# A change to a kernel

A Trainium2 kernel in raw Bass. Each change is traced through the code before it is run; then its result is given, and at the end why.

## The inputs

From the reference program:

~~~python
kernel_name = 'mk_adaln_d1_jaxref_r8_5e3a0b'
~~~

The reference program's inputs, by name, type and shape:

~~~text
L0_attn_x: float32 [4, 1024, 128]
L0_attn_W_q: float32 [128, 128]
L0_attn_W_k: float32 [128, 128]
L0_attn_W_v: float32 [128, 128]
L0_attn_W_o: float32 [128, 128]
L0_ffn_sg: float32 [352, 128]
L0_ffn_su: float32 [352, 128]
L0_ffn_sd: float32 [128, 352]
L0_ffn_rg: float32 [7, 352, 128]
L0_ffn_ru: float32 [7, 352, 128]
L0_ffn_rd: float32 [7, 128, 352]
L0_ffn_wr: float32 [7, 128]
L0_ffn_rb: float32 [7]
L0_c: float32 [4, 128]
L0_wmod: float32 [128, 768]
~~~

## The kernel

This version passes the check below. Parts that the changes do not touch are left out, as marked.

~~~python
from contextlib import ExitStack
import numpy as np
import concourse.bass as bass
from concourse import mybir
F32 = mybir.dt.float32
BF16 = mybir.dt.bfloat16
I32 = mybir.dt.int32
F32R = mybir.dt.float32r
ALU = mybir.AluOpType
ACT = mybir.ActivationFunctionType
AX = mybir.AxisListType
B, S, D = 4, 1024, 128
NH, DK = 16, 8
HQ = 4
NG = NH // HQ
NQ = B * NG
T = 128
TB = S // T
NT = B * TB
CH = 512
NP = 3
RUNS = ((0, NP), (0, 2), (0, 1))
KR = sum(b - a for a, b in RUNS) * DK
HG = 64
KS = HG - NP
HC = HQ // 2
VW = 32
NE, NI = 7, 352
EX = NE + 1
IC = [(0, 128), (128, 128), (256, 96)]
EPS = 1e-5
# ... lines 32 to 37 stand in the diff
GT = NT // GRP
GC = GB * S // CH
NC = GRP * GC
STG = (TOP * GB * S + NE * (T - 1)) // T
ST = GRP * STG
RW = D + 2 * NE
SB = 4
SU = 3 * SB
CST, _at = {}, 0
for _name, _w in (("before", T), ("ones", T), ("steps", GT), ("tiles", STG), ("token", NT), ("pad", RW), ("spare", ST)):
# ... lines 48 to 50 left out
STEPS = [(c, k, max(0, k - CG * c) * T) for c in range(S // CH) for k in range(CG * (c + 1))]
NS = len(STEPS)
HEAD_BANKS = [
    [(0, 0, T, True), (2, 0, 3 * T, True)],
    [(1, 0, 2 * T, True), (5, CH, 2 * T, True)],
    [(3, 0, CH, True)],
    [(4, CH, T, True), (6, CH, 3 * T, True)],
    [(7, CH, CH, True)],
] + [[(q, 0, CH, False)] for q in range(CG, TB)]
assert TB == 2 * CG == 8 and sum(w for bank in HEAD_BANKS for _, _, w, _ in bank) == T * TB * (TB + 1) // 2
# ... lines 61 to 75 stand in the diff
            total += STEP_COST + CH - q0
            slots.append((total, s * SLOTS + j))
    plan, at = [], 0
    for k, (_, group, kind, h, what) in enumerate(near + far):
        slot = next((x for end, x in slots if at < end * whole / total), NS * SLOTS - 1)
        if near and k == len(near) + min(3, len(far)):
            plan.append((slot, "shift", n + 1, None, None))
        plan.append((slot, kind, group, h, what))
        at += piece_cost(kind, what)
    if near and not far:
        plan.append((8 * SLOTS, "shift", n + 1, None, None))
    units = {NQ - 2: range(4), NQ - 1: range(4, 2 * (B - 1))}.get(n, ())
    if units:
        order = [("turn", units[0])]
        for u in units[1:]:
            order += [("turn", u), ("project", u - 1)]
        order.append(("project", units[-1]))
        first = 3 * SLOTS if n == NQ - 2 else 2
        plan += [(first + k * (NS * SLOTS - first - 2) // len(order), kind, n, None, u)
                 for k, (kind, u) in enumerate(order)]
    out = []
    for x in range(NS * SLOTS):
        if x == 3 * SLOTS and n:
            out.append((x, "norm", n - 1, None, 1))
        if x == 7 * SLOTS:
            out.append((x, "norm", n, None, 0))
# ... lines 102 to 124 stand in the diff
    with ctx:
        def sb(name, shape, dt=F32, at=None):
            return (at or ctx).enter_context(nc.sbuf_tensor(name, shape, dt))
        def sem(name):
            return ctx.enter_context(nc.semaphore(name))
# ... lines 130 to 155 left out
        oT = sb("oT", [D, 2, CH])
        wr = sb("wr", [D, NE])
        hT = sb("hT", [D, 2, CH])
        att = ExitStack()
        v_all = sb("v_all", [T, NQ, TB, HQ * DK], at=att)
# ... lines 161 to 168 stand in the diff
        leftmax = [sb(f"leftmax{m}", [T, HQ, TB - CG], at=att) for m in range(3)]
        mparts = [sb(f"mparts{m}", [HQ * TB, NP, T], BF16, at=att) for m in range(3)]
        mrest = sb("mrest", [HQ * TB, T], at=att)
        mneg = sb("mneg", [HQ * TB, T], at=att)
        junk = sb("junk", [T, RING, CH], at=att)
        outT = sb("outT", [128, 2, CH], at=att)
        recip = sb("recip", [T, CG, HQ], at=att)
        pre = ExitStack()
        wq = sb("wq", [D, 2, D], at=pre)
        wk = sb("wk", [D, 2, D], at=pre)
        wv = sb("wv", [D, D], at=pre)
        c_t = sb("c_t", [D, B], at=pre)
        c_s = sb("c_s", [D, B], at=pre)
        c_b = sb("c_b", [D, B, 128], at=pre)
        wmod = sb("wmod", [D, 6, D], at=pre)
# ... lines 184 to 190 stand in the diff
        ws_lo = sb("ws_lo", [D, 2, NI], F32R, at=att)
        w_raw = sb("w_raw", [D, 2, 2, NI], at=att)
        wds = sb("wds", [128, len(IC), D], at=att)
        wds_gated = sb("wds_gated", [128, B, len(IC), D], at=att)
        gtmp = outT
        att.close()
        moe = ctx
        rows = sb("rows", [T, NT, RW], at=moe)
# ... lines 199 to 237 left out
        ps = ctx.enter_context(nc.psum_tensor("ps", [128, 8, CH], F32))
# ... lines 239 to 243 left out
        s_ones = sem("s_ones")
# ... lines 245 to 268 left out
        s_sum = sem("s_sum")
# ... lines 270 to 273 left out
        s_v_free = sem("s_v_free")
        s_parts = sem("s_parts")
        s_spill = [sem(f"s_spill{m}") for m in range(2)]
        s_qk_in = [sem(f"s_qk_in{m}") for m in range(3)]
# ... lines 278 to 283 stand in the diff
        s_mparts = sem("s_mparts")
        s_m_in = [sem(f"s_m_in{m}") for m in range(3)]
        s_scores = sem("s_scores")
        s_exp = sem("s_exp")
# ... lines 288 to 355 left out
            return i + r // 3
        def ring_bank(x):
            return 5 + x % RING
        def ring_written(eng, x):
# ... lines 360 to 366 stand in the diff
                body((n - 1) // 3, (n - 1) % 3 + 1)
        def slot_steps(eng, first, last, body):
            for s in range(first, last + 1):
                body(0, s)
# ... lines 371 to 375 left out
        FIRST_PART = (slice(0, TB), slice(TB, NT))
# ... lines 377 to 382 left out
        def needs(eng, semaphore, value):
            if not (isinstance(value, int) and value <= 0):
                eng.wait_ge(semaphore, value)
        @block.sync
        def _(sp):
            sp.dma_start(c_t[:], c_d).then_inc(s_c, 16)
            xv = x_d.rearrange("(t p) d -> p t d", p=T)
            for b in range(B):
                sp.dma_start(xs[:, b * TB:(b + 1) * TB, :], xv[:, b * TB:(b + 1) * TB, :]).then_inc(s_x[b], 16)
            for dst, src in ((wo[:], wo_d), (tri[:], tri_d), (wr[:], wr_d),
                             (rb[:], rb_d[0:1, :].to_broadcast((128, NE))), (cst[:], cst_d)):
                sp.dma_start(dst, src).then_inc(s_in, 16)
# ... lines 395 to 408 stand in the diff
                k = ks_d[n].rearrange("p (d j g) s -> g (p d) j s", j=HC, g=2)
                for g in range(2):
                    at = g * HG
                    for first, stop in RUNS:
# ... lines 413 to 419 stand in the diff
            def load_shift(i, r):
                m = r % 3
                sp.wait_ge(s_mparts, quad(i, r) + 1)
                for g in range(2):
                    for p in range(NP):
                        row = g * HG + KS + p
                        sp.dma_start(qa[m][row:row + 1, :].rearrange("o (a t) -> o a t", t=T),
                                     mparts[m][g * HC * TB:(g + 1) * HC * TB, p, :]).then_inc(s_m_in[m], 16)
            UNIT = 16 * 2 * NP
            for b in range(B):
                spill(b)
                if b < 2:
                    sp.wait_ge(s_spill[b % 2], UNIT)
                    load_quad(0, b)
            for m in range(2):
                sp.wait_ge(s_spill[m], B // 2 * UNIT)
            load_shift(0, 0)
            sp.dma_start(w_raw[:, 0, 0, :], sw_g_d[0, :, :]).then_inc(s_ws_in, 16)
            sp.dma_start(w_raw[:, 0, 1, :], sw_u_d[0, :, :]).then_inc(s_ws_in, 16)
            for c, (i0, w) in enumerate(IC):
                sp.dma_start(wds[0:w, c, :], sw_d_d[0, i0:i0 + w, :]).then_inc(s_wds, 16)
            def body(i, r):
                n = quad(i, r)
                if not (isinstance(i, int) and n + 2 >= NQ):
                    if not (isinstance(i, int) and n == 0):
                        sp.wait_ge(s_scores, n * (2 * NS))
# ... lines 446 to 448 left out
                if isinstance(i, int) and n == NQ - 2:
                    pad0, _ = CST["pad"]
                    sp.wait_ge(s_in, 16 * 5)
                    sp.dma_start(slot_d.rearrange("(t p) c -> p t c", p=T),
                                 cst[:, pad0:pad0 + RW].unsqueeze(1).to_broadcast((T, ST, RW))).then_inc(s_pad_out, 16)
            quads(sp, body)
            def load_expert(e):
                if e == 0:
                    sp.wait_ge(s_ws_lo, 1)
                elif e >= 2:
                    sp.wait_ge(s_wlo, e - 1)
                sp.dma_start(w_raw[:, e % 2, 0, :], sw_g_d[1 + e, :, :]).then_inc(s_wraw[e % 2], 16)
# ... lines 461 to 467 stand in the diff
                load_expert(e)
            sp.wait_ge(s_scatter[0], 16 * TOP * GT)
            def load_rows(i, r):
                at = tile(i, r, -SB - 1)
                if at:
                    t, j, times = at
                    needs(sp, s_rowT, t - SB + 1)
                    needs(sp, s_meta, t - SB + 1)
                    sp.dma_start(srow[:, j, :], slot_d[bass.ds(t * T, T), :]).then_inc(s_srow[j], 16)
            stop = (ST - SB - 1) // SU
            second = (STG - SB - 1) // SU
# ... lines 479 to 483 left out
            sp.wait_ge(s_scatter[1], 16 * TOP * GT)
# ... lines 485 to 489 left out
            def read_results(g):
                for j in range(SB):
                    sp.wait_ge(s_y_out[j], 16 * ((STG * (g + 1) + SB - 1 - j) // SB))
                for n in range(g * GC, (g + 1) * GC):
                    for k in range(TOP):
                        sp.dma_start(y_in[k][:, n * CG:(n + 1) * CG, :], yv[k, :, n * CG:(n + 1) * CG, :]).then_inc(s_y_in[n], 16)
            def store(g):
                for n in range(g * GC, (g + 1) * GC):
                    sp.wait_ge(s_res, n + 1)
                    sp.dma_start(ov[:, n * CG:(n + 1) * CG, :], xs[:, n * CG:(n + 1) * CG, :]).then_inc(s_out, 16)
# ... lines 500 to 505 left out
            sp.wait_ge(s_out, 16 * NC)
        @block.gpsimd
        def _(pool):
# ... lines 509 to 511 left out
            for m in range(3):
                nc.gpsimd.memset(v4[m][:, :, :, DK:DK + 1], 1.0).then_inc(s_vzero, 1)
            pool.wait_ge(s_vzero, 6)
            def values(i, r):
                m = r % 3
                nc.gpsimd.tensor_copy(v4[m][:, :, :, 0:DK],
                                      v_all[:, bass.ds(quad(i, r), 1), :, :].rearrange("p n k (h d) -> p (n k) h d", h=HQ)
                                      ).then_inc(s_v4, 1)
            for n in range(2 * B):
                b, cols = n // 2, slice(n % 2 * CH, (n % 2 + 1) * CH)
                for w in range(2):
                    pool.wait_ge(s_mid, n * 2 + w + 1)
# ... lines 524 to 529 stand in the diff
                pool.wait_ge(s_raw, 4)
                pool.wait_ge(s_in, 16 * 5)
                for k, g in enumerate((gate_a, gate_b)):
                    row = g[:].rearrange("p b d -> p (b d)")
                    sign, mag = gtmp[:, 0, :], gtmp[:, 1, :]
                    nc.gpsimd.tensor_scalar(sign, row, 0.0, 2.0, ALU.is_ge, ALU.mult).then_inc(s_gsign, 1)
                    pool.wait_ge(s_gsign, 2 * k + 1)
                    nc.gpsimd.tensor_scalar(sign, sign, -1.0, None, ALU.add).then_inc(s_gsign, 1)
                    pool.wait_ge(s_gsign, 2 * k + 2)
                    nc.gpsimd.tensor_tensor(mag, row, sign, ALU.mult).then_inc(s_gmag, 1)
# ... lines 540 to 542 left out
                    nc.gpsimd.tensor_tensor(row, sign, mag, ALU.mult).then_inc(s_gates, 1)
                    pool.wait_ge(s_gates, k + 1)
                nc.gpsimd.tensor_scalar(mod2_rows[:, 1, :, :], mod2_rows[:, 1, :, :], 1.0, None, ALU.add).then_inc(s_gates, 1)
                nc.gpsimd.tensor_tensor(wo_gated[:], wo[:].unsqueeze(1).to_broadcast((D, B, D)), gate_a[:], ALU.mult).then_inc(s_wo, 1)
                pool.wait_ge(s_gates, 3)
            def shared_weights(n):
                if n == 0:
                    pool.wait_ge(s_ws_hi, 1)
                    nc.gpsimd.tensor_tensor(ws_lo[:], w_raw[:, 0, :, :], ws_hi[:].bitcast(F32), ALU.subtract).then_inc(s_ws_lo, 1)
# ... lines 552 to 556 left out
            def shift_parts(n):
                part = [mparts[n % 3][:, p, :] for p in range(NP)]
                pool.wait_ge(s_shift_free, n + 1)
                nc.gpsimd.tensor_tensor(mrest[:], mneg[:], part[0], ALU.subtract).then_inc(s_mrest, 1)
# ... lines 561 to 563 left out
                nc.gpsimd.tensor_tensor(part[2], mrest[:], part[1], ALU.subtract).then_inc(s_mparts, 1)
                pool.wait_ge(s_mparts, n + 1)
            def body(i, r):
# ... lines 567 to 571 left out
                for s, (c, k, q0) in enumerate(STEPS):
# ... lines 573 to 581 left out
                    nc.gpsimd.affine_select(out=p, in_=p, compare_op=ALU.is_ge, fill=0.0, base=0,
                                            pattern=[[0, HQ], [1, T]], channel_multiplier=-1).then_inc(s_mask, 1)
# ... lines 584 to 586 left out
            def scatter(k, t):
                nc.gpsimd.indirect_dma_start(slot_d, bass.IndirectOffsetOnAxis(ap=slot[:, k, t:t + 1], axis=0),
                                             rows[:, t, :], None).then_inc(s_scatter[t // GT], 16)
            def modulate_rows(n):
# ... lines 591 to 597 left out
                nc.gpsimd.tensor_tensor(rows[:, ts, 0:D], rows[:, ts, 0:D],
                                        mod2_rows[:, 0, b:b + 1, :].to_broadcast((T, CG, D)), ALU.add).then_inc(s_rows, 1)
# ... lines 600 to 617 left out
            def slot_step(i, r):
                at = tile(i, r, -2)
                if at:
# ... lines 621 to 626 left out
                    nc.gpsimd.tensor_tensor(s_dest[:, d:d + 1], srow[:, j, bass.ds(D + NE + e, 1)].bitcast(I32),
                                            cst[:, bass.ds(CST["spare"][0] + t, 1)].bitcast(I32), ALU.add).then_inc(s_meta, 1)
# ... lines 629 to 647 left out
            for n in range(GC, NC):
                ts = slice(n * CG, (n + 1) * CG)
                pool.wait_ge(s_y_in[n], 16 * TOP)
                nc.gpsimd.tensor_tensor(y_in[0][:, ts, :], y_in[0][:, ts, :], y_in[1][:, ts, :], ALU.add).then_inc(s_y_sum, 1)
        @block.scalar
        def _(act):
# ... lines 654 to 666 left out
            def normalise1(n):
                act.wait_ge(s_rstd, 1)
                for t in range(n * CG, (n + 1) * CG):
                    last = nc.scalar.activation(xn[:, t, :], xs[:, t, :], ACT.Identity, scale=rstd[:, t:t + 1],
                                                bias=nbias[:, t:t + 1])
                last.then_inc(s_xn, 1)
            def modulate(n):
                b, u = n // 2, n % 2
                act.wait_ge(s_tp, n + 1)
                act.sem_inc(s_seen_act, 1)
                nc.scalar.activation(hT[:, u, :], ps[:, u, :], ACT.Identity, scale=mod1[:, 0, b:b + 1],
                                     bias=mod1[:, 1, b:b + 1]).then_inc(s_hT, 1)
            def project(n):
                b, u, cols = n // 2, n % 2, slice(n % 2 * CH, (n % 2 + 1) * CH)
# ... lines 681 to 689 stand in the diff
                    v_all[:, b * NG:(b + 1) * NG, u * CG:(u + 1) * CG, :].rearrange("p g j e -> p j g e"),
                    ps[:, 6 + u, :].rearrange("p (j g e) -> p j g e", j=CG, g=NG), ACT.Copy).then_inc(s_v_free, 1)
            modulate(0)
            modulate(1)
# ... lines 694 to 701 left out
            for bank, dst in enumerate((gate_a[:], gate_b[:], mod2_rows[:, 0, :, :], mod2_rows[:, 1, :, :])):
                nc.scalar.activation(dst, ps[:, bank, :].rearrange("p (b d) -> p b d", b=B), ACT.Copy).then_inc(s_raw, 1)
            def shift_out(n):
                x = RING_INDEX["shift", n, None, None]
                neg = ps[0:HQ * TB, ring_bank(x), 0:T]
                ring_written(act, x)
                if n:
# ... lines 709 to 714 stand in the diff
                if n:
                    ring_written(act, RING_INDEX["norm", n - 1, None, c])
                nc.scalar.activation(outT[:, c, :], ps[:, 4, :], ACT.Copy).then_inc(s_outT, 1)
            def body(i, r):
                n = quad(i, r)
                first = isinstance(i, int) and n == 0
                for s, (c, k, q0) in enumerate(STEPS):
                    if not (first and s < 4):
                        act.wait_ge(s_pv, n * NS + s - 3)
                    for h in range(2):
# ... lines 725 to 730 stand in the diff
                        copy_out(i, r - 1, 1)
                    if s == 5:
                        copy_out(i, r, 0)
# ... lines 734 to 740 stand in the diff
                act.wait_ge(s_var2, g + 1)
                nc.scalar.activation(rstd[:, ts], rstd[:, ts], ACT.Sqrt).then_inc(s_std2, 1)
            def normalise(n):
                act.wait_ge(s_rstd2, 1 if n * CG < PART[0].stop else 2)
                for t in range(n * CG, (n + 1) * CG):
                    last = nc.scalar.activation(rows[:, t, 0:D], xs[:, t, :], ACT.Identity, scale=rstd[:, t:t + 1],
                                                bias=nbias[:, t:t + 1])
                last.then_inc(s_xn2, 1)
            def modulate2(n):
                b, u = n * CG // TB, n % 2
# ... lines 751 to 756 left out
                nc.scalar.activation(h2_hi[:, n * CH:(n + 1) * CH], ps[:, TURN[u], :], ACT.Identity,
                                     scale=mod2[:, 0, b:b + 1], bias=mod2[:, 1, b:b + 1]).then_inc(s_h2_hi, 1)
            def first_part(e):
                act.wait_ge(s_wraw[e % 2], 32 * (e // 2 + 1))
                nc.scalar.activation(w_hi[:, e, :, :], w_raw[:, e % 2, :, :], ACT.Copy).then_inc(s_whi, 1)
# ... lines 762 to 773 left out
            for u in range(2):
                act.wait_ge(s_ot, u + 1)
                nc.scalar.activation(oT[:, u, :], ps[:, u, :], ACT.Copy).then_inc(s_oT, 1)
# ... lines 777 to 809 left out
            def slot_step(i, r):
                at = tile(i, r, -1)
                if at:
                    t, j, _ = at
# ... lines 814 to 816 left out
                    nc.scalar.activation(h_hi[:, t2, :], ps[:, 0, 0:T], ACT.Copy).then_inc(s_h_hi, 1)
                at = tile(i, r, 0)
                if at:
                    t, j, _ = at
# ... lines 821 to 825 left out
                if at:
# ... lines 827 to 832 left out
                    nc.scalar.activation(y_s[:, j, :], ps[:, 6, 0:D], ACT.Copy, scale=s_weight[:, bass.ds(t, 1)]).then_inc(s_y, 1)
                at = tile(i, r, 1)
                if at:
                    t, j, _ = at
# ... lines 837 to 841 left out
                    nc.scalar.activation(hidT[0:w, t2, 2, :], ps[0:w, 5, 2 * T:3 * T], ACT.Copy).then_inc(s_hidT, 1)
            slot_steps(act, -1, ST + 1, slot_step)
        @block.vector
        def _(dve):
# ... lines 846 to 857 left out
            def variance(ts, done):
# ... lines 859 to 866 left out
                V.scalar_tensor_tensor(rstd[:, ts], part_a[:, ts], 0.25, part_b[:, ts], ALU.mult, ALU.add).then_inc(done, 1)
# ... lines 868 to 897 left out
            V.scalar_tensor_tensor(nbias[:, TB:NT], mean[:, TB:NT], -1.0, rstd[:, TB:NT], ALU.mult, ALU.mult).then_inc(s_rstd, 1)
            dve.wait_ge(s_rope, 32)
            for n in range(2 * B):
                b, u, cols = n // 2, n % 2, slice(n % 2 * CH, (n % 2 + 1) * CH)
                if b >= 2 and u == 0:
                    dve.wait_ge(s_spill[b % 2], 16 * 2 * NP)
                ra = [rot[:, u, w, 0, :] for w in range(2)]
                rb_ = [rot[:, u, w, 1, :] for w in range(2)]
                def products(w):
# ... lines 907 to 909 left out
                    V.tensor_tensor(ra[w], ps[:, 2 + 2 * w, :], cos[:, cols], ALU.mult)
                    V.tensor_tensor(rb_[w], ps[:, 3 + 2 * w, :], sin[:, cols], ALU.mult).then_inc(s_prod, 1)
                def rotated(w):
                    dve.wait_ge(s_prod, n * 2 + w + 3)
                    V.tensor_tensor(ra[w], ra[w], rb_[w], ALU.add).then_inc(s_sum, 1)
                def rest(w):
                    dve.wait_ge(s_hi, n * 2 + w + 1)
                    V.tensor_tensor(rb_[w], ra[w], qk_parts[:, b % 2, w, 0, cols], ALU.subtract).then_inc(s_rest, 1)
                products(0)
# ... lines 919 to 926 stand in the diff
                    last = V.tensor_tensor_reduce(out=junk[:, bank - 5, at:at + w], in0=ps[:, bank, at:at + w],
                                                  in1=tri[:, CH - w:CH], scale=1.0, scalar=LOW, op0=ALU.add, op1=ALU.max,
                                                  accum_out=rowmax[m][:, h, q:q + 1])
                    at += w
                return last
            def full_max(m):
                V.tensor_tensor(rowmax[m][:, :, CG:TB], rowmax[m][:, :, CG:TB], leftmax[m][:], ALU.max).then_inc(s_rowmax, 1)
            dve.wait_ge(s_in, 16 * 5)
# ... lines 935 to 941 stand in the diff
                    row = h % 2 * HC + h // 2
# ... lines 943 to 948 stand in the diff
                    last.then_inc(s_ring_free, 1)
                    if x == LAST_MAX[n]:
                        ring_taken(dve, x)
                        full_max(m)
                elif kind == "turn":
                    V.tensor_copy(oT[:, what % 2, :], ps[:, bank, :]).then_inc(s_ring_free, 1)
                elif kind == "project":
                    xt = xs[:, what * CG:(what + 1) * CG, :]
                    V.tensor_tensor(xt, xt, ps[:, bank, :].rearrange("p (j d) -> p j d", j=CG), ALU.add).then_inc(s_ring_free, 1)
                    ring_taken(dve, x)
                    tile_stats(what * CG, CG)
                elif kind == "norm":
# ... lines 961 to 964 left out
                    V.reciprocal(recip[:], src[:, :, :, DK]).then_inc(s_link, 1)
                    dve.wait_ge(s_link, chain[0] + 1)
                    dst = o_quads[:, c * CG:(c + 1) * CG, n:n + 1, :]
                    V.tensor_tensor(dst.rearrange("p j n (h d) -> p (j n) h d", h=HQ), src[:, :, :, 0:DK],
                                    recip[:].unsqueeze(3).to_broadcast((T, CG, HQ, DK)), ALU.mult).then_inc(s_ring_free, 1)
# ... lines 970 to 980 left out
            for u in range(2):
                n = 2 * b + u
                dve.wait_ge(s_proj, u + 1)
                V.tensor_tensor(xs[:, chunk(n), :], xs[:, chunk(n), :], ps[:, 2 + u, :].rearrange("p (j d) -> p j d", j=CG),
                                ALU.add).then_inc(s_x2, 1)
# ... lines 986 to 988 left out
            def second2(n):
                cols = slice(n * CH, (n + 1) * CH)
                dve.wait_ge(s_h2_hi, n + 1)
                dve.sem_inc(s_seen_dve, 1)
                V.tensor_tensor(h2_lo[:, cols], turned(n), h2_hi[:, cols].bitcast(F32), ALU.subtract).then_inc(s_split2, 1)
            def logits(n):
                dve.wait_ge(s_lg, n + 1)
                V.tensor_tensor(logit[:, chunk(n), :], ps[:, TURN[n % 2], 0:CG * NE].rearrange("p (j e) -> p j e", j=CG),
                                rb[:].unsqueeze(1).to_broadcast((T, CG, NE)), ALU.add).then_inc(s_lg_free, 1)
# ... lines 998 to 1002 left out
            def softmax_shift(g):
# ... lines 1004 to 1006 left out
                V.tensor_tensor(x, x, over(rsum[:], NE), ALU.subtract).then_inc(s_max7, 1)
# ... lines 1008 to 1076 left out
                link(V.tensor_tensor(passed[:], table("tiles", 1).unsqueeze(2).to_broadcast((1, STG, NE)),
                                     end[0:1, :].unsqueeze(1).to_broadcast((1, STG, NE)), ALU.is_ge))
                link(V.reduce_sum(expert_f[:], passed[:], AX.X))
                V.tensor_scalar(expert[:, g * STG:(g + 1) * STG], expert_f[:], float(NE - 1), None, ALU.min).then_inc(s_expert, 1)
            def modulate_rows(n):
# ... lines 1082 to 1086 left out
                V.tensor_tensor(rows[:, ts, 0:D], rows[:, ts, 0:D],
                                mod2_rows[:, 0, b:b + 1, :].to_broadcast((T, CG, D)), ALU.add).then_inc(s_rows_second, 1)
# ... lines 1089 to 1094 left out
            def shared_sum(n):
                dve.wait_ge(s_dn, n + 1)
                V.tensor_tensor(xs[:, chunk(n), :], xs[:, chunk(n), :], ps[:, 4, :].rearrange("p (j d) -> p j d", j=CG),
                                ALU.add).then_inc(s_shared, 1)
            def second_part(e):
                dve.wait_ge(s_whi, e + 1)
                V.tensor_tensor(w_lo[:, e, :, :], w_raw[:, e % 2, :, :], w_hi[:, e, :, :].bitcast(F32),
                                ALU.subtract).then_inc(s_wlo, 1)
# ... lines 1103 to 1178 left out
            def combine(n, part):
# ... lines 1180 to 1186 left out
                else:
                    V.tensor_tensor(xs[:, ts, :], xs[:, ts, :], acc[:, n % 2, :, :], ALU.add).then_inc(s_res, 1)
            first_combine = ST - 3 * GC + 1
            def slot_step(i, r):
                at = tile(i, r, -1)
                if at:
                    t, j, _ = at
                    t2 = j % 2
                    dve.wait_ge(s_h_hi, t + 1)
                    V.tensor_tensor(h_lo[:, t2, :], ps[:, 0, 0:T], h_hi[:, t2, :].bitcast(F32), ALU.subtract).then_inc(s_h_lo, 1)
                at = tile(i, r, 0)
                if at:
                    t, j, _ = at
# ... lines 1200 to 1206 left out
            for n in range(GC, NC):
# ... lines 1208 to 1211 left out
                V.tensor_tensor(xs[:, ts, :], xs[:, ts, :], acc[:, n % 2, :, :], ALU.add).then_inc(s_res, 1)
        @block.tensor
        def _(pe):
            MM = nc.tensor.matmul
# ... lines 1216 to 1231 left out
            for n in range(2 * B):
# ... lines 1233 to 1241 left out
                elif n >= 2:
                    pe.wait_ge(s_v_free, n - 1)
                for j in range(CG):
                    last = MM(ps[:, 6 + u, j * D:(j + 1) * D], hT[:, u, j * T:(j + 1) * T], wv[:], start=True, stop=True)
                last.then_inc(s_v, 1)
                if n + 2 < 2 * B:
                    turn(n + 2)
            pe.wait_ge(s_prod, 2 * 2 * B + 2)
            pe.wait_ge(s_cb, 1)
            for bank, j in enumerate((2, 5, 3, 4)):
# ... lines 1252 to 1264 stand in the diff
                _, kind, n, h, what = RING_PIECES[x]
                m, bank = n % 3, ring_bank(x)
                ring_taken(pe, x - RING)
# ... lines 1268 to 1274 stand in the diff
                        last = nc.tensor.transpose(ps[:, bank, j * T:(j + 1) * T], o_rows[:, u * CG + j, b, :], eye[:])
                elif kind == "project":
                    b, u = what // 2, what % 2
                    pe.wait_ge(s_wo, 1)
                    ring_taken(pe, RING_INDEX["turn", n, None, what])
                    for j in range(CG):
                        last = MM(ps[:, bank, j * D:(j + 1) * D], oT[:, u, j * T:(j + 1) * T], wo_gated[:, b, :],
                                  start=True, stop=True)
                elif kind == "shift":
                    pe.wait_ge(s_rowmax, n + 1)
                    last = nc.tensor.transpose(ps[0:HQ * TB, bank, 0:T],
                                               rowmax[m][:].rearrange("p h q -> p (h q)"), eye[:])
                else:
                    pe.wait_ge(s_outT, 2 * n + what + 1)
                    for j in range(CG):
                        last = nc.tensor.transpose(ps[:, bank, j * T:(j + 1) * T], outT[:, what, j * T:(j + 1) * T], eye[:])
                last.then_inc(s_ring, 1)
            pe.wait_ge(s_v_free, 2 * B)
            pe.wait_ge(s_ones, 16 * 3 * 2 * 2)
# ... lines 1294 to 1310 left out
            def body(i, r):
                n, m = quad(i, r), r % 3
                first = isinstance(i, int) and n == 0
                pe.wait_ge(s_m_in[m], (third(i, r) + 1) * (16 * 2 * NP))
                todo, group = list(RING_AT[n]), [None]
                def ring_entries(slot):
                    while todo and RING_PIECES[todo[0]][0] <= slot:
                        h = RING_PIECES[todo[0]][3]
                        ring_write(todo.pop(0))
                        group[0] = h % 2 if h is not None else None
                for s, (c, kb, q0) in enumerate(STEPS):
                    for pair in range(HC):
                        if not (first and s == 0):
                            pe.wait_ge(s_exp, n * (2 * NS) + 2 * s + pair - 1)
# ... lines 1325 to 1331 stand in the diff
                        ring_entries(s * SLOTS + pair)
                    if s >= 2:
                        values_product(i, r, s - 2)
                    elif not first:
                        values_product(i, r - 1, NS - 2 + s)
                    ring_entries(s * SLOTS + 2)
            pe.wait_ge(s_raw, 4)
            quads(pe, body)
# ... lines 1340 to 1346 stand in the diff
                    last = nc.tensor.transpose(ps[:, u, j * T:(j + 1) * T],
                                               o_rows[:, u * CG + j, b, :], eye[:])
                last.then_inc(s_ot, 1)
            def turn_normalised(n):
# ... lines 1351 to 1357 stand in the diff
                for j in range(CG):
                    last = nc.tensor.transpose(ps[:, TURN[u], j * T:(j + 1) * T], rows[:, n * CG + j, 0:D], eye[:])
                last.then_inc(s_tp2, 1)
            def router(n):
                pe.wait_ge(s_h2_hi, n + 1)
                for j in range(CG):
                    last = MM(ps[:, TURN[n % 2], j * NE:(j + 1) * NE], turned(n)[:, j * T:(j + 1) * T], wr[:], start=True, stop=True)
                last.then_inc(s_lg, 1)
            def counts(g):
                pe.wait_ge(s_sel, g + 1)
                needs(pe, s_slot, TOP * g)
                for name, at in (("before", 0), ("ones", 1)):
                    c0, w = CST[name]
# ... lines 1371 to 1373 left out
            def gate_up(n, pieces=range(len(IC))):
                cols = slice(n * CH, (n + 1) * CH)
# ... lines 1376 to 1448 left out
            def slot_step(i, r):
# ... lines 1450 to 1457 left out
                if at:
                    t, j, _ = at
# ... lines 1460 to 1469 left out
                if at:
                    t, j, _ = at
# ... lines 1472 to 1480 left out
                if at:
                    t, j, _ = at
# ... lines 1483 to 1489 left out
def kernel(L0_attn_x, L0_attn_W_q, L0_attn_W_k, L0_attn_W_v, L0_attn_W_o, L0_ffn_sg, L0_ffn_su, L0_ffn_sd,
# ... lines 1491 to 1493 left out
    def rows(w, swap):
# ... lines 1495 to 1507 left out
    cst = {"before": np.arange(T)[:, None] < np.arange(T)[None, :], "ones": np.ones((T, T)),
           "steps": np.tile(T * np.arange(GT), (T, 1)), "tiles": np.tile(np.arange(STG), (T, 1)),
           "token": np.arange(T)[:, None] + T * np.arange(NT)[None, :] + ST * T,
           "pad": np.zeros((T, RW)),
           "spare": (np.arange(T)[:, None] + T * np.arange(ST)[None, :]).astype(np.int32).view(np.float32)}
    cst = np.concatenate([cst[name].astype(np.float32) for name in CST], axis=1)
    def experts(shared, routed):
        return np.concatenate([np.asarray(shared)[None], np.asarray(routed)])
    vals = [
        np.asarray(L0_attn_x).reshape(B * S, D), both(L0_attn_W_q), both(L0_attn_W_k),
        np.asarray(L0_attn_W_v).T, np.asarray(L0_attn_W_o).T,
        experts(L0_ffn_sg, L0_ffn_rg).transpose(0, 2, 1), experts(L0_ffn_su, L0_ffn_ru).transpose(0, 2, 1),
# ... lines 1520 to 1526 stand in the diff
    for name, a in zip(_INS, vals):
        a = np.ascontiguousarray(a)
        arrays[f"in_{name}"] = a
        args.append(nc.dram_tensor(f"in_{name}", a.shape, mybir.dt.from_np(a.dtype), kind="ExternalInput").ap())
    out = nc.dram_tensor("out", (B * S, D), F32, kind="ExternalOutput").ap()
    adaln_block(nc, *args, out)
    r = run_bass_kernel_spmd(nc, [arrays], core_ids=[0])
    return r.results[0]["out"].reshape(B, S, D)
~~~

## The check

Each version is built for the chip and then run in the instruction-level simulator with its race detector on. The run must end, and the outputs must be finite and agree with the reference within bounds. A version can fail by a data race, a semaphore race, a deadlock, NaN or inf, wrong values, a read of memory that it has not written, or a refusal by the build. The simulator fills memory that was never written with NaN and refuses most reads of bytes that still belong to an earlier tile.

## Change 1, to the kernel above

~~~diff
--- before.py
+++ after.py
@@ -32,6 +32,8 @@
 SCALE = float(DK) ** -0.5
 LOW = -3.0e38
 CG = CH // T
+DW = CH // 2
+KW = S + DW
 TOP = 2
 GRP = 2
 GB = B // GRP
@@ -61,15 +63,26 @@
 SLOTS = 3
 STEP_COST = 60
 RING = 3
-def head_pieces(j):
-    order = [("masked" if bank[0][3] else "plain", tuple((q, k0, w) for q, k0, w, _ in bank)) for bank in HEAD_BANKS]
-    return [(kind, 2 * j + g, what) for kind, what in order for g in range(2)]
+PAIRED = (((7, 6), (5, 4)), ((7, 6),))
+def head_pieces(j, paired):
+    masked = [("masked", 2 * j + g, tuple((q, k0, w) for q, k0, w, _ in bank))
+              for bank in HEAD_BANKS if bank[0][3] for g in range(2)]
+    alone = [q for q in range(CG, TB) if q not in sum(paired, ())]
+    others = masked + [("plain", 2 * j + g, ((q, 0, CH),)) for q in alone for g in range(2)]
+    out = []
+    for t, rows in enumerate(paired):
+        inner = others[len(others) * t // len(paired):len(others) * (t + 1) // len(paired)]
+        out += [("diff", 2 * j + g, rows) for g in range(2)] + inner[:2]
+        out += [("left", 2 * j + g, rows) for g in range(2)] + inner[2:]
+    return out
 def piece_cost(kind, what):
-    return sum(w + 70 for _, _, w in what)
+    if kind == "diff":
+        return 0
+    return 2 * (DW + 70) if kind == "left" else sum(w + 70 for _, _, w in what)
 def quad_pieces(n):
-    near = [("max", n + 1) + x for x in head_pieces(1)] if n + 1 < NQ else []
-    far = [("max", n + 2) + x for x in head_pieces(0)] if n + 2 < NQ else []
-    whole = sum(piece_cost(k, w) for j in range(HC) for k, _, w in head_pieces(j))
+    near = [("max", n + 1) + x for x in head_pieces(1, PAIRED[1])] if n + 1 < NQ else []
+    far = [("max", n + 2) + x for x in head_pieces(0, PAIRED[0])] if n + 2 < NQ else []
+    whole = sum(piece_cost(k, w) for j in range(HC) for k, _, w in head_pieces(j, PAIRED[j]))
     slots, total = [], 0
     for s, (_, _, q0) in enumerate(STEPS):
         for j in range(SLOTS):
@@ -102,23 +115,24 @@
         out += [e for e in plan if e[0] == x]
     return out
 def first_pieces():
-    out = [(None, kind, 0, h, what) for j in range(HC) for kind, h, what in head_pieces(j)]
+    out = [(None, kind, 0, h, what) for j in range(HC) for kind, h, what in head_pieces(j, PAIRED[0])]
     out.append((None, "shift", 0, None, None))
-    return out + [(None, kind, 1, h, what) for kind, h, what in head_pieces(0)]
+    return out + [(None, kind, 1, h, what) for kind, h, what in head_pieces(0, PAIRED[0])]
 RING_PIECES, RING_AT = [], {}
 for _n, _pieces in [("first", first_pieces())] + [(n, quad_pieces(n)) for n in range(NQ)] + [("last", [(None, "norm", NQ - 1, None, 1)])]:
     RING_AT[_n] = range(len(RING_PIECES), len(RING_PIECES) + len(_pieces))
     RING_PIECES += _pieces
 RING_INDEX = {e[1:]: x for x, e in enumerate(RING_PIECES)}
-SHIFTS = [x for x, e in enumerate(RING_PIECES) if e[1] == "shift"]
-TAKEN = {x: (SHIFTS.index(x) if x in SHIFTS else x - sum(y < x for y in SHIFTS)) for x in range(len(RING_PIECES))}
-SHIFT_STEP = {RING_PIECES[x][2]: RING_PIECES[x][0] // SLOTS for x in SHIFTS if RING_PIECES[x][0] is not None}
+BY_ACT = {kind: [x for x, e in enumerate(RING_PIECES) if e[1] == kind] for kind in ("shift", "diff")}
+BY_DVE = [x for x, e in enumerate(RING_PIECES) if e[1] not in BY_ACT]
+TAKEN = {x: t for which in (BY_DVE, *BY_ACT.values()) for t, x in enumerate(which)}
+SHIFT_STEP = {RING_PIECES[x][2]: RING_PIECES[x][0] // SLOTS for x in BY_ACT["shift"] if RING_PIECES[x][0] is not None}
 LAST_MAX = {n: max(x for x, e in enumerate(RING_PIECES) if e[2] == n and e[3] is not None) for n in range(NQ)}
 FIRST_MAX = {n: min(x for x, e in enumerate(RING_PIECES) if e[2] == n and e[3] is not None) for n in range(NQ)}
 def adaln_block(nc, x_d, wq_d, wk_d, wv_d, wo_d, sw_g_d, sw_u_d, sw_d_d, wr_d, rb_d, c_d, wmod_d,
                 cos_d, sin_d, eye_d, tri_d, cst_d, ones_d, out_d):
     qs_d = nc.dram_tensor("q_parts_scratch", [NQ, NP, DK * HQ, S], BF16, kind="Internal").ap()
-    ks_d = nc.dram_tensor("k_parts_scratch", [NQ, NP, DK * HQ, S], BF16, kind="Internal").ap()
+    ks_d = nc.dram_tensor("k_parts_scratch", [NQ, NP, DK * HQ, KW], BF16, kind="Internal").ap()
     slot_d = nc.dram_tensor("slot_rows_scratch", [ST * T, RW], F32, kind="Internal").ap()
     y_d = nc.dram_tensor("routed_results_scratch", [TOP * B * S + ST * T, D], F32, kind="Internal").ap()
     ctx = ExitStack()
@@ -161,8 +175,10 @@
         qa, ka = [None] * 3, [None] * 3
         for m in (1, 2, 0):
             qa[m] = sb(f"qa{m}", [128, HC * S], BF16, at=att)
-            ka[m] = sb(f"ka{m}", [128, HC * S], BF16, at=att)
-        sb("spare", [T, 12 * CH - T], at=att)
+            ka[m] = sb(f"ka{m}", [128, HC * KW], BF16, at=att)
+        above = sb("above", [T, 2, CH], at=att)
+        kd = sb("kd", [128, 2, 2, DW], at=att)
+        sb("spare", [T, 12 * CH - T - 2 * CH - 4 * DW - 3 * HC * DW // 2], at=att)
         v4 = [sb(f"v4_{m}", [T, TB, HQ, VW], at=att) for m in range(3)]
         tri = sb("tri", [T, CH], at=att)
         rowmax = [sb(f"rowmax{m}", [T, HQ, TB], at=att) for m in range(3)]
@@ -184,7 +200,7 @@
         cos = sb("cos", [128, S], at=pre)
         sin = sb("sin", [128, S], at=pre)
         rot = sb("rot", [128, 2, 2, 2, CH], at=pre)
-        qk_parts = sb("qk_parts", [128, 2, 2, NP, S], BF16, at=pre)
+        qk_parts = sb("qk_parts", [128, 2, 2, NP, KW], BF16, at=pre)
         pre.close()
         probs = [sb(f"probs{m}", [T, HQ, CH], at=att) for m in range(4)]
         ws_hi = sb("ws_hi", [D, 2, NI], F32R, at=att)
@@ -278,6 +294,12 @@
         s_ring = sem("s_ring")
         s_ring_free = sem("s_ring_free")
         s_shift_free = sem("s_shift_free")
+        s_above = sem("s_above")
+        s_kd = sem("s_kd")
+        s_kd_hi = sem("s_kd_hi")
+        s_kd_rest = sem("s_kd_rest")
+        s_kd_mid = sem("s_kd_mid")
+        s_kd_low = sem("s_kd_low")
         s_mrest = sem("s_mrest")
         s_mid_part = sem("s_mid_part")
         s_rowmax = sem("s_rowmax")
@@ -360,7 +382,7 @@
             eng.wait_ge(s_ring, x + 1)
         def ring_taken(eng, x):
             if x >= 0:
-                eng.wait_ge(s_shift_free if x in SHIFTS else s_ring_free, TAKEN[x] + 1)
+                eng.wait_ge({"shift": s_shift_free, "diff": s_above}.get(RING_PIECES[x][1], s_ring_free), TAKEN[x] + 1)
         def quads(eng, body):
             body(0, 0)
             for n in range(1, NQ):
@@ -395,14 +417,16 @@
             for m in range(3):
                 for g in range(2):
                     sp.dma_start(ka[m][g * HG + KR:(g + 1) * HG, :], ones_d.bitcast(BF16)).then_inc(s_ones, 16)
-                    sp.dma_start(qa[m][g * HG + KR:g * HG + KS, :], ones_d[0:KS - KR, :].bitcast(BF16)).then_inc(s_ones, 16)
+                    sp.dma_start(qa[m][g * HG + KR:g * HG + KS, :], ones_d[0:KS - KR, 0:HC * S // 2].bitcast(BF16)).then_inc(s_ones, 16)
             def spill(b):
                 for p, cut in enumerate((s_hi, s_mid, s_parts)):
                     for w, scr in enumerate((qs_d, ks_d)):
                         sp.wait_ge(cut, (b * 2 + 1) * 2 + w + 1)
+                        if w:
+                            sp.wait_ge((s_kd_hi, s_kd_mid, s_kd_low)[p], b + 1)
                         at = NP - 1 - p if w else p
                         dst = scr[b * NG:(b + 1) * NG, at, :, :].rearrange("g r s -> r g s")
-                        sp.dma_start(dst, qk_parts[:, b % 2, w, p, :]).then_inc(s_spill[b % 2], 16)
+                        sp.dma_start(dst, qk_parts[:, b % 2, w, p, 0:KW if w else S]).then_inc(s_spill[b % 2], 16)
             def load_quad(i, r):
                 n, m = quad(i, r), r % 3
                 q = qs_d[n].rearrange("p (d j g) s -> g (p d) j s", j=HC, g=2)
@@ -413,7 +437,7 @@
                         rows_in = (stop - first) * DK
                         q0, k0 = first * DK, (NP - stop) * DK
                         dst_q = qa[m][at:at + rows_in, :].rearrange("r (j s) -> r j s", j=HC)
-                        dst_k = ka[m][at:at + rows_in, :].rearrange("r (j s) -> r j s", j=HC)
+                        dst_k = ka[m][at:at + rows_in, :].rearrange("r (j s) -> r j s", s=KW)
                         sp.dma_start(dst_q, q[g, q0:q0 + rows_in, :, :]).then_inc(s_qk_in[m], 16)
                         sp.dma_start(dst_k, k[g, k0:k0 + rows_in, :, :]).then_inc(s_qk_in[m], 16)
                         at += rows_in
@@ -461,7 +485,7 @@
                 sp.dma_start(w_raw[:, e % 2, 1, :], sw_u_d[1 + e, :, :]).then_inc(s_wraw[e % 2], 16)
             load_expert(0)
             load_expert(1)
-            sp.wait_ge(s_ring_free, len(RING_PIECES) - len(SHIFTS))
+            sp.wait_ge(s_ring_free, len(BY_DVE))
             for c, (i0, w) in enumerate(IC):
                 sp.dma_start(wd[0:w, :, c, :], sw_d_d[1:EX, i0:i0 + w, :].rearrange("e p h -> p e h")).then_inc(s_wd, 16)
             for e in range(2, NE):
@@ -524,6 +548,10 @@
                     pool.sem_inc(s_seen_pool, 1)
                     nc.gpsimd.tensor_tensor(qk_parts[:, b % 2, w, 2, cols], rot[:, n % 2, w, 1, :], qk_parts[:, b % 2, w, 1, cols],
                                             ALU.subtract).then_inc(s_parts, 1)
+                if n % 2 == 0:
+                    pool.wait_ge(s_kd_mid, b + 1)
+                    nc.gpsimd.tensor_tensor(qk_parts[:, b % 2, 1, 2, S:KW], kd[:, b % 2, 1, :], qk_parts[:, b % 2, 1, 1, S:KW],
+                                            ALU.subtract).then_inc(s_kd_low, 1)
             pool.wait_ge(s_v_free, 2 * B)
             values(0, 0)
             def gates():
@@ -681,9 +709,15 @@
                 for w in range(2):
                     act.wait_ge(s_sum, n * 2 + w + 1)
                     nc.scalar.activation(qk_parts[:, b % 2, w, 0, cols], rot[:, u, w, 0, :], ACT.Copy).then_inc(s_hi, 1)
+                if u == 0:
+                    act.wait_ge(s_kd, b + 1)
+                    nc.scalar.activation(qk_parts[:, b % 2, 1, 0, S:KW], kd[:, b % 2, 0, :], ACT.Copy).then_inc(s_kd_hi, 1)
                 for w in range(2):
                     act.wait_ge(s_rest, n * 2 + w + 1)
                     nc.scalar.activation(qk_parts[:, b % 2, w, 1, cols], rot[:, u, w, 1, :], ACT.Copy).then_inc(s_mid, 1)
+                if u == 0:
+                    act.wait_ge(s_kd_rest, b + 1)
+                    nc.scalar.activation(qk_parts[:, b % 2, 1, 1, S:KW], kd[:, b % 2, 1, :], ACT.Copy).then_inc(s_kd_mid, 1)
                 act.wait_ge(s_v, n + 1)
                 act.sem_inc(s_seen_act, 1)
                 nc.scalar.activation(
@@ -709,6 +743,14 @@
                     act.wait_ge(s_mparts, n)
                 nc.scalar.activation(mneg[:], neg, ACT.Copy, scale=-1.0)
                 nc.scalar.activation(mparts[n % 3][:, 0, :], neg, ACT.Copy, scale=-1.0).then_inc(s_shift_free, 1)
+            def left_of(x):
+                return RING_INDEX[("left",) + RING_PIECES[x][2:]]
+            def keep_above(x):
+                t = TAKEN[x]
+                if t >= 2:
+                    ring_taken(act, left_of(BY_ACT["diff"][t - 2]))
+                ring_written(act, x)
+                nc.scalar.activation(above[:, t % 2, :], ps[:, ring_bank(x), :], ACT.Relu).then_inc(s_above, 1)
             def copy_out(i, r, c):
                 n = quad(i, r)
                 act.wait_ge(s_pv, n * NS + CG + c * 2 * CG)
@@ -725,6 +767,9 @@
                         act.wait_ge(s_scores, n * (2 * NS) + 2 * s + h + 1)
                         nc.scalar.activation(probs[s % 4][:, 2 * h:2 * h + 2, 0:CH - q0], ps[:, 2 * h:2 * h + 2, q0:CH],
                                              ACT.Exp, scale=SCALE).then_inc(s_exp, 1)
+                        for x in RING_AT[n]:
+                            if x in BY_ACT["diff"] and (s, h) == (RING_PIECES[x][0] // SLOTS, min(RING_PIECES[x][0] % SLOTS, 1)):
+                                keep_above(x)
                     if n + 1 < NQ and s == SHIFT_STEP[n + 1]:
                         shift_out(n + 1)
                     if s == 1 and not first:
@@ -734,7 +779,11 @@
                     if s == 7 and first:
                         act.wait_ge(s_ws_in, 32)
                         nc.scalar.activation(ws_hi[:], w_raw[:, 0, :, :], ACT.Copy).then_inc(s_ws_hi, 1)
-            shift_out(0)
+            for x in RING_AT["first"]:
+                if RING_PIECES[x][1] == "diff":
+                    keep_above(x)
+                elif RING_PIECES[x][1] == "shift":
+                    shift_out(0)
             quads(act, body)
             def deviation(g):
                 ts = PART[g]
@@ -919,8 +968,16 @@
                 products(1)
                 rotated(0)
                 rotated(1)
+                if u == 0:
+                    if b >= 2:
+                        dve.wait_ge(s_kd_low, b - 1)
+                    dve.wait_ge(s_sum, n * 2 + 2)
+                    V.tensor_tensor(kd[:, b % 2, 0, :], ra[1][:, 0:DW], ra[1][:, DW:CH], ALU.subtract).then_inc(s_kd, 1)
                 rest(0)
                 rest(1)
+                if u == 0:
+                    dve.wait_ge(s_kd_hi, b + 1)
+                    V.tensor_tensor(kd[:, b % 2, 1, :], kd[:, b % 2, 0, :], qk_parts[:, b % 2, 1, 0, S:KW], ALU.subtract).then_inc(s_kd_rest, 1)
             def masked_maxima(m, bank, h, parts):
                 at = 0
                 for q, k0, w in parts:
@@ -935,7 +992,7 @@
             def ring_item(x):
                 _, kind, n, h, what = RING_PIECES[x]
                 m, bank = n % 3, ring_bank(x)
-                if kind == "shift":
+                if kind in BY_ACT:
                     return
                 ring_written(dve, x)
                 if h is not None:
@@ -943,6 +1000,14 @@
                     dve.sem_inc(s_seen_dve, 1)
                     if kind == "masked":
                         last = masked_maxima(m, bank, row, what)
+                    elif kind == "left":
+                        t = TAKEN[RING_INDEX["diff", n, h, what]]
+                        dve.wait_ge(s_above, t + 1)
+                        for k, q in enumerate(what):
+                            cols = slice(k * DW, (k + 1) * DW)
+                            last = V.tensor_tensor_reduce(out=junk[:, bank - 5, cols], in0=ps[:, bank, cols],
+                                                          in1=above[:, t % 2, cols], scale=1.0, scalar=LOW, op0=ALU.add,
+                                                          op1=ALU.max, accum_out=leftmax[m][:, row, q - CG:q - CG + 1])
                     else:
                         q = what[0][0]
                         last = V.reduce_max(leftmax[m][:, row, q - CG:q - CG + 1], ps[:, bank, :], AX.X)
@@ -1252,13 +1317,12 @@
                 for b in range(B):
                     last = MM(ps[:, bank, b * D:(b + 1) * D], c_b[:, b, :], wmod[:, j, :], start=True, stop=True)
             last.then_inc(s_modps, 1)
-            def row_scores(m, bank, kind, h, what):
-                g0, c0 = h % 2 * HG, h // 2 * S
-                parts = what
+            def row_scores(m, bank, h, parts):
+                g0, c0, d0 = h % 2 * HG, h // 2 * S, h // 2 * KW
                 at = 0
                 for q, k0, w in parts:
                     last = MM(ps[:, bank, at:at + w], qa[m][g0:g0 + KS, c0 + q * T:c0 + (q + 1) * T],
-                              ka[m][g0:g0 + KS, c0 + k0:c0 + k0 + w], start=True, stop=True)
+                              ka[m][g0:g0 + KS, d0 + k0:d0 + k0 + w], start=True, stop=True)
                     at += w
                 return last
             def ring_write(x):
@@ -1268,7 +1332,10 @@
                 if h is not None:
                     if x == FIRST_MAX[n]:
                         pe.wait_ge(s_qk_in[m], (n // 3 + 1) * (2 * 2 * len(RUNS) * 16))
-                    last = row_scores(m, bank, kind, h, what)
+                    parts = what
+                    if kind in ("diff", "left"):
+                        parts = tuple((q, S if kind == "diff" else DW, DW) for q in what)
+                    last = row_scores(m, bank, h, parts)
                 elif kind == "turn":
                     b, u = what // 2, what % 2
                     for j in range(CG):
@@ -1325,7 +1392,7 @@
                         for g in ((1, 0) if group[0] == 0 else (0, 1)):
                             at = pair * S
                             last = MM(ps[:, 2 * pair + g, q0:CH],
-                                      ka[m][g * HG:(g + 1) * HG, at + kb * T:at + (kb + 1) * T],
+                                      ka[m][g * HG:(g + 1) * HG, pair * KW + kb * T:pair * KW + (kb + 1) * T],
                                       qa[m][g * HG:(g + 1) * HG, at + c * CH + q0:at + (c + 1) * CH], start=True, stop=True)
                             group[0] = g
                         last.then_inc(s_scores, 1)
@@ -1340,7 +1407,7 @@
             values_product(5, 0, NS - 2)
             values_product(5, 0, NS - 1)
             ring_write(RING_AT["last"][0])
-            pe.wait_ge(s_ring_free, len(RING_PIECES) - len(SHIFTS))
+            pe.wait_ge(s_ring_free, len(BY_DVE))
             b = B - 1
             for u in range(2):
                 for j in range(CG):
@@ -1351,7 +1418,7 @@
                 u = n % 2
                 pe.wait_ge(s_xn2, n + 1)
                 if n < 2:
-                    pe.wait_ge(s_ring_free, len(RING_PIECES) - len(SHIFTS))
+                    pe.wait_ge(s_ring_free, len(BY_DVE))
                 else:
                     pe.wait_ge(s_h2_hi, n - 1)
                     pe.wait_ge(s_lg_free, n - 1)
@@ -1520,7 +1587,7 @@
         experts(L0_ffn_sd, L0_ffn_rd).transpose(0, 2, 1), np.asarray(L0_ffn_wr).T,
         np.asarray(L0_ffn_rb).reshape(1, NE), np.asarray(L0_c).T, np.asarray(L0_wmod),
         cos.astype(np.float32), sin.astype(np.float32), np.eye(128, dtype=np.float32), tri, cst,
-        np.repeat(np.array([0] * (KS - KR) + [0x3F803F80] * NP, np.uint32)[:, None], HC * S // 2, axis=1).view(np.float32),
+        np.repeat(np.array([0] * (KS - KR) + [0x3F803F80] * NP, np.uint32)[:, None], HC * KW // 2, axis=1).view(np.float32),
     ]
     nc = bacc.Bacc("TRN2", target_bir_lowering=False, num_devices=1)
     arrays, args = {}, []
~~~

### Trace

1. The hunks, in order.
- Constants: `DW` = 256, `KW` = 1280.
- Planner: `PAIRED`, `head_pieces`, `piece_cost`, `quad_pieces`; new kinds "diff" and "left".
- `SHIFTS` gives way to `BY_ACT`, `BY_DVE` and a new `TAKEN`. `ks_d` becomes KW wide.
- SBUF: wider `ka`, new `above` and `kd`, smaller `spare`, wider `qk_parts`.
- Six semaphores (`s_above`, `s_kd*`); `ring_taken` picks among three.
- SP: ones loads, spill waits, K reload.
- Pool: low part of the K difference. Scalar: high and mid parts, `keep_above`, its place in `body` and in the first pieces.
- Vector: the subtractions, the "left" reduction. Tensor: KW offsets, diff/left operands, final waits. Host: wider ones array.

2. Arithmetic. `kd` is K[0:256] - K[256:512]. Diff scores are q·(ka-kb), Relu keeps the positive part, and left uses `(q, DW, DW)`, so it gives q·kb. The sum is max(q·ka, q·kb), and the maximum over 256 columns covers all 512 left keys. Each ring bank gets 2*256 = 512 columns, so `ps[:, ring_bank(x), :]` is fully written. The result is only the softmax shift, so small rounding is harmless.

3. Are all rows covered? j=0 has pairs (7,6),(5,4) and `alone` empty. j=1 in `near` has (7,6) plus plain 4 and 5. The first quad uses `PAIRED[0]` for both heads. Masked banks are unchanged, 5*2 = 10. Every `leftmax` entry is written. `LAST_MAX` falls on a masked or plain piece, which Vector handles, so `full_max` is still called.

4. Semaphore indices. Vector returns early on `kind in BY_ACT`, and `TAKEN` numbers each list separately. Diffs increment `s_above`, shifts `s_shift_free`, the rest `s_ring_free`. Keys `(kind, n, h, what)` are unique, and `left_of` builds ("left", n, h, rows), which exists.

5. Slots for a middle quad. Step costs are 572, 444, 316, 188, five of 572, 444, 316, 188, times 3: 15984. Masked pieces cost 3120 per g; j=0 is 6240+2608 = 8848, j=1 is 6240+1304+2328 = 9872, `whole` = 18720, ratio 1.171.
- Near diffs: at=0, slot 0; the next two pieces (at 0 and 652) are also slot 0; lefts are in slots 1 and 2.
- Far diffs: at=9872, i.e. 8429, slot 18. Shift: at=10524, i.e. 8986, slot 19, step 6. Lefts: slots 20 and 21.
- Second far diffs: at=14366, i.e. 12266, slot 25, step 8.

6. Does Tensor wait on Scalar while Scalar waits on Tensor? In slot 0 the fourth piece waits for diff 0 through `ring_taken(pe, x - RING)`. Scalar runs `keep_above` after exp (0,0), whose scores precede `ring_entries(s * SLOTS + pair)`. Slots 3s+2 map to h=1 through `min(..., 1)`, also already scored. No cycle there.

7. Could Scalar take a later diff before the shift of the same step? `shift_out` runs after both halves of step 6. Diffs of step 6 are in slot 18, before the shift in ring order; the next are in step 8. Three entries past the shift is the norm at slot 21, in step 7, by which time Tensor has issued both score pairs of step 6. For n=14 there are no far pieces and the shift sits in slot 24, long after its near diffs in slot 0. Closed.

8. Does `copy_out` get trapped? At step 1 it needs the previous quad's last `values_product`, issued in Tensor's step 1 before slot 5; at step 5 it needs product 3, issued before slot 17. Neither depends on a later Scalar action. Closed.

9. `above` reuse. Diff t writes `above[:, t % 2, :]` after `ring_taken(act, left_of(...t - 2))`. Lefts of one pair precede the next pair of diffs in ring order (d,d,i,i,L,L), so the wait is attainable. Vector reads after `dve.wait_ge(s_above, t + 1)`. The two left reductions share one increment on the second; the Trainium skill's PSUM page says the Vector queue is strict FIFO. Is `junk` rewritten too early? The same bank's previous user is x-3 or, if Vector skipped that (a diff or the shift), x-6 or an earlier one; each was awaited before Tensor wrote x.

10. `kd` chain for batch b:
- Vector waits `s_sum` n*2+2, writes part 0, increments `s_kd`. Scalar has already issued both highs, so it waits `s_kd` b+1 and writes the high part.
- Vector waits `s_kd_hi` b+1 after `rest(1)`, writes `kd[.., 1, :]`. Scalar's mid casts wait `s_rest`, already ahead of that; then `s_kd_rest`, then the mid part. Pool waits `s_kd_mid` and writes the low part.
No circle: `s_kd` is raised before `rest`. At b=2, `s_kd_low` >= 1 means batch 0 finished, covering readers of both halves.

11. `qk_parts[.., S:KW]` at b=2 overwrites bytes that a DMA of b=0 read. Vector waits `s_spill[b % 2]` for 96 = 6*16 before `s_kd`, and Scalar and Pool follow it. The new spills wait for the matching part at b+1. Closed; `rot` is protected since `s_kd_hi` follows the completed subtraction.

12. DMA shapes. `ka` is HC*KW = 2560 bf16; ones is 1280 fp32 words wide, 2560 bf16, 16 rows. The `qa` slice 0:1024 gives 2048 bf16. `dst_k` splits with s=KW into [rows, 2, 1280], matching `k`. `(p d)` strides are 32*KW and 4*KW, so they merge. DMA counts stay 12 for ones and 12 per quad, so `16 * 3 * 2 * 2` and the `s_qk_in` values hold.

13. Operand legality. Diff and left matmuls take `qa` and `ka` from the same start partition, 0 or 64, with 61 rows and 256 columns. The reduction has one PSUM and one SBUF input, as the skill's PSUM page permits. Scalar reads PSUM into fp32 SBUF. Pool touches only SBUF.

14. Space. `above` 4096 + `kd` 4096 + `ka` 3*1024 = 11264 bytes; `spare` shrinks by 1024+1024+768 = 2816 words = 11264 bytes. `v4` onward keeps its address. `qk_parts` grows 6144 bytes in `pre`: 56864 to 63008, against 51712 for the later tail. The persistent tensors are left out, so the total cannot be formed; this remains open.

15. Moved bytes. `ka0` now ends at 44032 from the start of `att`, formerly 40960, and `kd`/`above` lie in the old `spare`. Their last reads come before or during quad 15's scores. Printed writers of `moe` names run after the quad loops; the `wd` load waits `len(BY_DVE)`. The declarations of the other `moe` tensors are left out. `ws_hi`, `w_raw` and `wds` overlay `qk_parts`, and their loads follow the complete spill waits.

16. Weighing. No printed fault was found. The riskiest new access is Scalar's write of `above` against Vector's reads, closed by `ring_taken(act, left_of(BY_ACT["diff"][t - 2]))`; the likeliest deadlock, diff against shift, is closed by slots 18, 19 and 25. The residual doubt is the 6144-byte growth of `pre`. The forecast is that it passes.

Verdict before the run: it passes the check (chance of passing: 77 in 100).

### Result

The version passed the check. It also gave the right result on a Trainium2 chip.

## Why change 1 passed

A near version failed with a data race:

~~~text
PsumBankConflict: PSUM bank conflict (core 0): PE WRITE(ps) and the earlier PE WRITE(ps) both use PSUM bank 5, partitions 0-31, and nothing orders them: the earlier instruction is PE instruction #117 and engine PE is only synchronized with PE instructions through #100. PSUM collision: two Tensor Engine matmuls from different row tiles (stationary operands at SBUF partitions 0 and 64, tiling mode 64x128) write the same PSUM bank quadrant (partitions 0-127 and 0-127) without ordering. The PE array runs different row tiles of one tiling mode concurrently; on trn2 this is NRT error 1004 (PSUM_COLLISION) at 4 or more fp32 columns per matmul and silently wrong sums at 1-2 columns.
[cut]
~~~

From that version to this one (the hunks that bear on the fault; 4 others are left out):

~~~diff
--- before.py
+++ after.py
@@ -64,14 +64,16 @@
 STEP_COST = 60
 RING = 3
-PAIRED = (7, 6, 5)
-ALL_PAIRED = (7, 6, 5, 4)
+PAIRED = (((7, 6), (5, 4)), ((7, 6),))
 def head_pieces(j, paired):
     masked = [("masked", 2 * j + g, tuple((q, k0, w) for q, k0, w, _ in bank))
               for bank in HEAD_BANKS if bank[0][3] for g in range(2)]
-    plain = [("plain", 2 * j + g, ((q, 0, CH),)) for q in range(CG, TB) if q not in paired for g in range(2)]
+    alone = [q for q in range(CG, TB) if q not in sum(paired, ())]
+    others = masked + [("plain", 2 * j + g, ((q, 0, CH),)) for q in alone for g in range(2)]
     out = []
-    for t, q in enumerate(paired):
-        out += [("diff", 2 * j, q), ("left", 2 * j, q)] + masked[len(masked) * t // len(paired):len(masked) * (t + 1) // len(paired)]
-    return out + plain
+    for t, rows in enumerate(paired):
+        inner = others[len(others) * t // len(paired):len(others) * (t + 1) // len(paired)]
+        out += [("diff", 2 * j + g, rows) for g in range(2)] + inner[:2]
+        out += [("left", 2 * j + g, rows) for g in range(2)] + inner[2:]
+    return out
 def piece_cost(kind, what):
     if kind == "diff":
@@ -998,10 +1002,11 @@
                         last = masked_maxima(m, bank, row, what)
                     elif kind == "left":
-                        dve.wait_ge(s_above, TAKEN[x - 1] + 1)
-                        for g in range(2):
-                            cols = slice(g * DW, (g + 1) * DW)
+                        t = TAKEN[RING_INDEX["diff", n, h, what]]
+                        dve.wait_ge(s_above, t + 1)
+                        for k, q in enumerate(what):
+                            cols = slice(k * DW, (k + 1) * DW)
                             last = V.tensor_tensor_reduce(out=junk[:, bank - 5, cols], in0=ps[:, bank, cols],
-                                                          in1=above[:, TAKEN[x - 1] % 2, cols], scale=1.0, scalar=LOW, op0=ALU.add,
-                                                          op1=ALU.max, accum_out=leftmax[m][:, g * HC + h // 2, what - CG:what - CG + 1])
+                                                          in1=above[:, t % 2, cols], scale=1.0, scalar=LOW, op0=ALU.add,
+                                                          op1=ALU.max, accum_out=leftmax[m][:, row, q - CG:q - CG + 1])
                     else:
                         q = what[0][0]
@@ -1321,27 +1326,15 @@
                     at += w
                 return last
-            def paired_scores(x, m, j, q):
-                for g, second in ((0, 0), (1, 1), (1, 0), (0, 1)):
-                    k0 = j * KW + (DW if second else S)
-                    last = MM(ps[:, ring_bank(x + second), g * DW:(g + 1) * DW], qa[m][g * HG:g * HG + KS, j * S + q * T:j * S + (q + 1) * T],
-                              ka[m][g * HG:g * HG + KS, k0:k0 + DW], start=True, stop=True)
-                    if g != second:
-                        last.then_inc(s_ring, 1)
             def ring_write(x):
                 _, kind, n, h, what = RING_PIECES[x]
                 m, bank = n % 3, ring_bank(x)
-                if kind == "left":
-                    return
                 ring_taken(pe, x - RING)
-                if kind == "diff":
-                    if x == FIRST_MAX[n]:
-                        pe.wait_ge(s_qk_in[m], (n // 3 + 1) * (2 * 2 * len(RUNS) * 16))
-                    ring_taken(pe, x + 1 - RING)
-                    paired_scores(x, m, h // 2, what)
-                    return
                 if h is not None:
                     if x == FIRST_MAX[n]:
                         pe.wait_ge(s_qk_in[m], (n // 3 + 1) * (2 * 2 * len(RUNS) * 16))
-                    last = row_scores(m, bank, h, what)
+                    parts = what
+                    if kind in ("diff", "left"):
+                        parts = tuple((q, S if kind == "diff" else DW, DW) for q in what)
+                    last = row_scores(m, bank, h, parts)
                 elif kind == "turn":
                     b, u = what // 2, what % 2
~~~

The easiest place to break is which row tiles fill one ring bank. The Tensor engine reads `qa` and `ka` at partition 0 or 64, chosen by `h % 2 * HG`, and the diff and left scores put two matmuls of `DW` columns into one bank.

The near version's `paired_scores` looped `for g, second in ((0, 0), (1, 1), (1, 0), (0, 1))` and wrote `ps[:, ring_bank(x + second), g * DW:(g + 1) * DW]`. Bank x therefore got g=0 at partition 0 and g=1 at partition 64, with no wait between them. The message reports such a pair: bank 5, stationary operands at 0 and 64, mode 64x128, with the earlier write at PE instruction #117 while PE is synchronized with its own instructions only through #100. The pair is likely the (0, 0) and (1, 0) matmuls of a diff piece. Disjoint columns do not help.

Here a bank holds one head and two query rows: `("diff", 2 * j + g, rows)`, expanded by `parts = tuple((q, S if kind == "diff" else DW, DW) for q in what)` and issued by `row_scores` with one `g0` for every part. A later piece of the other row tile reaches the bank only after `ring_taken(pe, x - RING)`, which waits for its reader.

The rule is in the message and in the Trainium skill's PSUM page: different row tiles of one tiling mode must not write one bank and quadrant unordered.

The trace in hindsight. The forecast was right, but the trace never tested the risk that decided the near version. Step 13 noted that each matmul starts at partition "0 or 64" and closed on operand legality. It did not ask whether both starts meet in one bank. Step 16 named the `above` buffer as the riskiest access instead. Steps 6, 7 and 9 do carry weight: they close the deadlock and reuse risks. The slot numbers 18, 19 and 25, the 15984 and 18720 totals, the 11264 bytes and the growth from 56864 to 63008 all recount correctly.

Steps 14 and 15 left open the SBUF total and the unprinted `moe` declarations. The pass settles that this layout builds and runs without a reported overlap.

To carry over. When a change packs several small-K matmuls into one PSUM bank, list the start partition of each one's stationary operand. Keep a bank and quadrant to one row tile, or put a completion wait or an explicit drain between writes to it from different row tiles of one tiling mode, even where their columns are disjoint.
